# A change to a kernel

A Trainium2 kernel in raw Bass. Each change is traced through the code before it is run; then its result is given, and at the end why.

## The inputs

From the reference program:

~~~python
kernel_name = 'mk_macaron_d1_jaxref_r8_b28879'
_drawn_inputs = setup_inputs
def setup_inputs(seed: int=0):
    np.random.seed(seed)
    _w = jnp.asarray
    def _L0_attn_setup():
        import jax, jax.numpy as jnp
        import numpy as np
        D_MODEL = 256
        D_HEAD = 128
        N_HEADS = 16
        D_LATENT = 64
        B = 2
        S = 256
        key = jax.random.key(seed)
        ks = jax.random.split(key, 6)
        sc = 0.02
        return {'x': jax.random.normal(ks[0], (B, S, D_MODEL), jnp.float32), 'W_down': jax.random.normal(ks[1], (D_LATENT, D_MODEL), jnp.float32) * sc, 'W_uk': jax.random.normal(ks[2], (N_HEADS * D_HEAD, D_LATENT), jnp.float32) * sc, 'W_uv': jax.random.normal(ks[3], (N_HEADS * D_HEAD, D_LATENT), jnp.float32) * sc, 'W_q': jax.random.normal(ks[4], (N_HEADS * D_HEAD, D_MODEL), jnp.float32) * sc, 'W_o': jax.random.normal(ks[5], (D_MODEL, N_HEADS * D_HEAD), jnp.float32) * sc}
    _L0_attn_in = _L0_attn_setup()
    def _L0_ffn_setup():
        import jax, jax.numpy as jnp
        import numpy as np
        import math
        NUM_EXPERTS = 12
        TOP_K = 2
        CAP_FACTOR = 1.25
        key = jax.random.key(seed)
        k0, k1, k2, k3, k4 = jax.random.split(key, 5)
        B, S, H, F = (4, 512, 256, 32)
        hidden_states = jax.random.normal(k0, (B, S, H), jnp.float32)
        gate_w = jax.random.normal(k1, (NUM_EXPERTS, H), jnp.float32) * 0.02
        w1 = jax.random.normal(k2, (NUM_EXPERTS, F, H), jnp.float32) * 0.02
        w2 = jax.random.normal(k3, (NUM_EXPERTS, H, F), jnp.float32) * 0.02
        w3 = jax.random.normal(k4, (NUM_EXPERTS, F, H), jnp.float32) * 0.02
        return dict(hidden_states=hidden_states, gate_w=gate_w, w1=w1, w2=w2, w3=w3)
    _L0_ffn_in = _L0_ffn_setup()
    _d = {'L0_attn_x': _L0_attn_in['x'], 'L0_attn_W_down': _L0_attn_in['W_down'], 'L0_attn_W_uk': _L0_attn_in['W_uk'], 'L0_attn_W_uv': _L0_attn_in['W_uv'], 'L0_attn_W_q': _L0_attn_in['W_q'], 'L0_attn_W_o': _L0_attn_in['W_o'], 'L0_ffn_gate_w': _L0_ffn_in['gate_w'], 'L0_ffn_w1': _L0_ffn_in['w1'], 'L0_ffn_w2': _L0_ffn_in['w2'], 'L0_ffn_w3': _L0_ffn_in['w3']}
    _x0 = _d['L0_attn_x']
    _d['L0_attn_x'] = jax.random.normal(jax.random.fold_in(jax.random.key(seed), 1), (2, 512, 256), dtype=_x0.dtype)
    del _x0
    return _d
def setup_inputs(seed=0):
    import zlib
    import numpy as np
    out = dict(_drawn_inputs(seed))
    spreads = {}
    factors = {'L0_attn_W_down': 7.206,
     'L0_attn_W_uk': 8.0,
     'L0_attn_W_uv': 6.324,
     'L0_attn_W_q': 8.0,
     'L0_attn_W_o': 6.436,
     'L0_ffn_gate_w': 8.0,
     'L0_ffn_w1': 8.0,
     'L0_ffn_w2': 8.0,
     'L0_ffn_w3': 8.0}
    for name, (base, spread) in spreads.items():
        noise = np.random.default_rng([zlib.crc32(name.encode()), seed]).standard_normal(out[name].shape)
        drawn = base * np.exp(spread * noise) if base else spread * noise
        out[name] = jnp.asarray(drawn.astype(out[name].dtype))
    for name, factor in factors.items():
        out[name] = (out[name] * factor).astype(out[name].dtype)
    return out
~~~

## The kernel

This version passes the check below. Parts that the changes do not touch are left out, as marked.

~~~python
import concourse.bass as bass
from concourse import mybir
from contextlib import ExitStack
def bass_macaron_moe_mla_moe(
    nc: bass.Bass,
    x_in: bass.AP,
    W_down: bass.AP,
    W_uk: bass.AP,
    W_uv: bass.AP,
    W_q: bass.AP,
    W_o: bass.AP,
    gate_w: bass.AP,
    w1: bass.AP,
    w2: bass.AP,
    w3: bass.AP,
    out: bass.AP,
):
    F32 = mybir.dt.float32
    BF16 = mybir.dt.bfloat16
    FP16 = mybir.dt.float16
    I32 = mybir.dt.int32
    ALU = mybir.AluOpType
    ACT = mybir.ActivationFunctionType
    AX = mybir.AxisListType
    P = 128
    B, SEQ, D = x_in.shape
    T = B * SEQ
    NB = T // P
    SB = SEQ // P
    DC = D // P
    HALF = T // 2
    HB = HALF // P
    E, F, _ = w1.shape
    EF = E * F
    FC = EF // P
    EPC = P // F
    CAP = -(-T * 5 // (E * 4))
    LAT = W_down.shape[0]
    H = W_uk.shape[0] // P
    NP = H // 2
    SCALE = 1.0 / float(P) ** 0.5
    EPS = 1e-5
    HUGE = 1.5e38
    HEAD_UNITS = [[(0, 2, 0), (0, 0, 3 * P)], [(0, 3, 0)], [(0, 1, 0), (1, 1, 2 * P)],
                  [(1, 2, 0), (1, 0, 3 * P)], [(1, 3, 0)]]
    HU = len(HEAD_UNITS)
    UNITS = 2 * HU
    SEQ_DONE = {2: 0, 4: 1}
    SCORE_BANK = [0, 1, 2, 0, 1, 2, 0, 1, 2, 1]
    HELD_BY = [-4, -1, -2, 0, 1, 2, 3, 4, 5, 7]
    x_d = x_in.rearrange("b s d -> (b s) d").rearrange("(n p) d -> p n d", p=P)
    out_d = out.rearrange("b s d -> (b s) d").rearrange("(n p) d -> p n d", p=P)
    ctx = ExitStack()
    with ctx:
        def sb(name, shape, dt):
            return ctx.enter_context(nc.sbuf_tensor(name, shape, dt))
        def sem(name):
            return ctx.enter_context(nc.semaphore(name))
# ... lines 59 to 61 left out
        onesb = sb("onesb", [P, P], BF16)
# ... lines 63 to 66 left out
        X = sb("X", [P, NB, D], F32)
        xn = sb("xn", [P, NB, D], F32)
        xT = sb("xT", [P, DC, T], F32)
        xT_hi = sb("xT_hi", [P, DC, T], FP16)
# ... lines 71 to 99 left out
        w3n = sb("w3n", [P, FC, D], F32)
# ... lines 101 to 103 left out
        gateT = sb("gateT", [P, DC, E], F32)
# ... lines 105 to 127 left out
        nmax = sb("nmax", [P, UNITS, 2], F32)
        rsum = sb("rsum", [P, B, SB], F32)
        cst = sb("cst", [P, B, SB, LAT], F32)
        bank = [ctx.enter_context(nc.psum_tensor(f"bank{i}", [P, 512], F32)) for i in range(8)]
        ld = {n: sem(f"ld_{n}") for n in ("x0", "x1", "gate", "w1", "w3", "w2", "wd", "wq", "wuk", "wuv", "wo")}
        consts = sem("consts")
        const_step = sem("const_step")
        var_ready = [sem(f"var_ready{i}") for i in range(3)]
        std_ready = [sem(f"std_ready{i}") for i in range(3)]
        xn_ready = [sem(f"xn_ready{i}") for i in range(3)]
        xT_ps = [sem(f"xT_ps{i}") for i in range(3)]
        xT_32 = [sem(f"xT_32_{i}") for i in range(2)]
        xThi_ready = [sem(f"xThi_ready{i}") for i in range(3)]
        xTlo_ready = [sem(f"xTlo_ready{i}") for i in range(3)]
        lg_ps = [sem(f"lg_ps{i}") for i in range(2)]
# ... lines 143 to 150 left out
        z_ready = [sem(f"z_ready{i}") for i in range(2)]
# ... lines 152 to 156 left out
        hTlo_dve = [sem(f"hTlo_dve{i}") for i in range(2)]
        y_ps = [sem(f"y_ps{i}") for i in range(2)]
        x_added = [sem(f"x_added{i}") for i in range(3)]
        w_ps = sem("w_ps")
        w_hi = sem("w_hi")
        w_lo = sem("w_lo")
        m_ps = sem("m_ps")
        m_hi = sem("m_hi")
        m_lo = sem("m_lo")
        woT_ps = sem("woT_ps")
        woT_ready = sem("woT_ready")
        n_ps = sem("n_ps")
        n_hi = sem("n_hi")
# ... lines 170 to 197 left out
        def weight_splits():
            for n, wT in enumerate((w1T, w3T)):
                for c in range(DC):
                    yield bank[2 * n + c][:, 0:EF], [t[:, c, :] for t in wT]
            yield bank[4][:, 0:2 * D], [t[:, 0:2, :].rearrange("p j d -> p (j d)") for t in w2T]
            yield bank[5][:, 0:D], [t[:, 2, :] for t in w2T]
            src = bank[5][:, D:D + DC * LAT].rearrange("p (c l) -> p c l", c=DC)
            yield src.unsqueeze(2).to_broadcast([P, DC, 2, LAT]), [t[:, :, :, :] for t in wdT]
        N_W = 2 * DC + 3
        GATE_AT = D + DC * LAT
        def tokens(t):
            return slice(t * HALF, (t + 1) * HALF)
        def blk(n):
            return slice(n * P, (n + 1) * P)
        def beyond(i, j):
            return isinstance(i, int) and i * UNITS + j >= NP * UNITS
        @block.sync
        def _(sp):
            sp.dma_start(X[:, 0:HB, :], x_d[:, 0:HB, :]).then_inc(ld["x0"], 16)
            sp.dma_start(X[:, HB:NB, :], x_d[:, HB:NB, :]).then_inc(ld["x1"], 16)
            sp.dma_start(gaten[:, :], gate_w).then_inc(ld["gate"], 16)
            for c in range(DC):
                sp.dma_start(w2n[:, c, :].rearrange("p (e f) -> p e f", e=E),
                             w2[:, blk(c), :].rearrange("e p f -> p e f")).then_inc(ld["w2"], 16)
            sp.dma_start(wdn[:, :], W_down).then_inc(ld["wd"], 16)
            sp.dma_start(wq, W_q.rearrange("(h p) d -> p h d", p=P)).then_inc(ld["wq"], 16)
            sp.dma_start(wuk[:, :, :], W_uk.rearrange("(h p) l -> p h l", p=P)).then_inc(ld["wuk"], 16)
            sp.dma_start(wo, W_o.rearrange("(c p) n -> p c n", p=P)).then_inc(ld["wo"], 16)
            sp.dma_start(wuv[:, :, :], W_uv.rearrange("(h p) l -> p h l", p=P)).then_inc(ld["wuv"], 16)
            sp.wait_ge(woT_ready, 8)
            with sp.Fori(0, NP) as i:
                for t in range(2):
                    sp.wait_ge(u_lo, i * 2 + (t + 1))
                    for side in range(2):
                        for part in range(2):
                            sp.dma_start(uc[LAT * part:LAT * (part + 1), bass.ds(i * 2 + side, 1), tokens(t)],
                                         stage[LAT * side:LAT * (side + 1), 0, part:part + 1, tokens(t)]).then_inc(u_moved[t], 16)
            for n in range(NB):
                sp.wait_ge(x_added[2], n + 1)
                sp.dma_start(out_d[:, n, :], X[:, n, :]).then_inc(stored, 16)
            sp.wait_ge(stored, 16 * NB)
        @block.gpsimd
        def _(pool):
            nc.gpsimd.memset(ident[:, :], 0.0)
            nc.gpsimd.memset(tri[:, :], 1.0)
            nc.gpsimd.memset(onesb[:, :], 1.0)
            nc.gpsimd.memset(maskneg[:, :], 0.0)
            nc.gpsimd.memset(sel[:, :, :], 0.0)
            nc.gpsimd.memset(lat[:, :, LAT:LAT + 1], 1.0)
            nc.gpsimd.iota(rank_i[:, :, :], pattern=[[0, NB], [-1, E]], base=E, channel_multiplier=0).then_inc(const_step, 1)
            pool.wait_ge(const_step, 1)
            nc.gpsimd.affine_select(out=ident[:, :], in_=ident[:, :], compare_op=ALU.not_equal, fill=1.0,
                                    base=0, pattern=[[-1, P]], channel_multiplier=1)
            nc.gpsimd.affine_select(out=tri[:, :], in_=tri[:, :], compare_op=ALU.is_ge, fill=0.0,
                                    base=0, pattern=[[1, P]], channel_multiplier=-1)
            nc.gpsimd.affine_select(out=maskneg[:, :], in_=maskneg[:, :], compare_op=ALU.is_ge, fill=-1e30,
                                    base=0, pattern=[[-1, P]], channel_multiplier=1)
            nc.gpsimd.tensor_copy(rank[:, :, :], rank_i[:, :, :])
            nc.gpsimd.affine_select(out=sel[:, :, :], in_=sel[:, :, :], compare_op=ALU.not_equal, fill=1.0,
                                    base=0, pattern=[[EPC, FC], [1, EPC], [0, F]], channel_multiplier=-1).then_inc(const_step, 1)
            pool.wait_ge(const_step, 2)
            nc.gpsimd.tensor_copy(identb[:, :], ident[:, :])
            nc.gpsimd.affine_select(out=sel[:, :, :], in_=sel[:, :, :], compare_op=ALU.not_equal, fill=1.0,
                                    base=E, pattern=[[EPC, FC], [1, EPC], [0, F]], channel_multiplier=-1).then_inc(consts, 1)
            def ffn(L):
                k = 0
                for t in range(2):
                    for c in range(DC):
                        k += 1
                        pool.wait_ge(xThi_ready[2 * L], k)
                        nc.gpsimd.tensor_tensor(xT_lo[:, c, tokens(t)], xT[:, c, tokens(t)], xT_hi[:, c, tokens(t)],
                                                ALU.subtract).then_inc(xTlo_ready[2 * L], 1)
                for s in range(0, 2 * FC, 2):
                    t, j = divmod(s, FC)
                    pool.wait_ge(hThi_ready[L], s + 1)
                    nc.gpsimd.tensor_tensor(hT_lo[:, j, tokens(t)], g[:, j, tokens(t)], hT_hi[:, j, tokens(t)],
                                            ALU.subtract).then_inc(hTlo_pool[L], 1)
            ffn(0)
            pool.wait_ge(n_hi, 4)
            with pool.Fori(0, H - 1) as h:
                for b in range(B):
                    pool.wait_ge(ctx_free, h * B + (B + b + 1))
                    nc.gpsimd.tensor_copy(c_hi[:, SB * b:SB * (b + 1), bass.ts(h, LAT)], cst[:, b, :, :]).then_inc(chi_ready, 1)
                    pool.wait_ge(chi_ready, h * B + (b + 1))
                    nc.gpsimd.tensor_tensor(c_lo[:, SB * b:SB * (b + 1), bass.ts(h, LAT)], cst[:, b, :, :],
                                            c_hi[:, SB * b:SB * (b + 1), bass.ts(h, LAT)], ALU.subtract).then_inc(clo_ready, 1)
            ffn(1)
        @block.scalar
        def _(act):
            act.dma_start(w1n[:, :, :], w1.rearrange("e f d -> (e f) d").rearrange("(j p) d -> p j d", p=P)).then_inc(ld["w1"], 16)
            act.dma_start(w3n[:, :, :], w3.rearrange("e f d -> (e f) d").rearrange("(j p) d -> p j d", p=P)).then_inc(ld["w3"], 16)
            def layernorm_std(i, t):
                act.wait_ge(var_ready[i], t + 1)
                half = slice(t * HB, (t + 1) * HB)
                nc.scalar.activation(std[:, half], ve[:, half], ACT.Sqrt).then_inc(std_ready[i], 1)
            def split_xT(L, t):
                for c in range(DC):
                    act.wait_ge(xT_32[L], DC * t + c + 1)
                    nc.scalar.copy(xT_hi[:, c, tokens(t)], xT[:, c, tokens(t)]).then_inc(xThi_ready[2 * L], 1)
            def ffn(L):
                def copy_h1(s):
                    act.wait_ge(h_ps[L], s + 1)
                    if s >= 2:
                        act.wait_ge(z_ready[L], s - 1)
                    nc.scalar.copy(h1c[:, s % 2, :], bank[2 * (s % 2)][:, :]).then_inc(h1_ready[L], 1)
                def silu(s):
                    t, j = divmod(s, FC)
                    act.wait_ge(z_ready[L], s + 1)
                    nc.scalar.activation(g[:, j, tokens(t)], g[:, j, tokens(t)], ACT.Silu).then_inc(silu_ready[L], 1)
                def split_h(s):
                    t, j = divmod(s, FC)
                    act.wait_ge(hw_ready[L], s + 1)
                    nc.scalar.copy(hT_hi[:, j, tokens(t)], g[:, j, tokens(t)]).then_inc(hThi_ready[L], 1)
                copy_h1(0)
                copy_h1(1)
                split_xT(L, 1)
                silu(0)
                silu(1)
                act.wait_ge(dlt_ready[L], 1)
                nc.scalar.activation(e2[:, :], dlt[:, :], ACT.Exp).then_inc(e2_ready[L], 1)
                for s in range(2, 2 * FC - 1):
                    copy_h1(s)
                    if s > 2:
                        silu(s - 1)
                split_h(0)
                copy_h1(5)
                silu(4)
                split_h(1)
                silu(5)
                for s in range(2, 2 * FC):
                    split_h(s)
            layernorm_std(0, 0)
            for k, (src, dst) in enumerate(weight_splits()):
                act.wait_ge(w_ps, N_W if k >= N_W - 2 else k + 1)
                nc.scalar.copy(dst[0], src).then_inc(w_hi, 1)
                if k == 2 * DC - 1:
                    split_xT(0, 0)
                    layernorm_std(0, 1)
            ffn(0)
            for k in range(4):
                act.wait_ge(m_ps, k + 1)
                c, hg = divmod(k, 2)
                nc.scalar.activation(Mq[0][:, c, 8 * hg:8 * hg + 8, :].rearrange("p h l -> p (h l)"), bank[4 + k][:, :],
                                     ACT.Copy, scale=SCALE).then_inc(m_hi, 1)
            layernorm_std(1, 0)
            layernorm_std(1, 1)
            for k in range(8):
                act.wait_ge(woT_ps, k + 1)
                nc.scalar.copy(woT[:, 2 * k:2 * k + 2, :].rearrange("p h d -> p (h d)"), bank[k % 4][:, :]).then_inc(woT_ready, 1)
            for k in range(2 * DC):
                t, c = divmod(k, DC)
                act.wait_ge(xT_ps[1], k + 1)
                nc.scalar.copy(xT_hi[:, c, tokens(t)], bank[k][:, :]).then_inc(xThi_ready[1], 1)
            def split_queries(i, t):
                if not isinstance(i, int):
                    act.wait_ge(u_moved[t], i * 64)
                act.wait_ge(u_ps, i * 2 + (t + 1))
                nc.scalar.copy(stage[:, 0, 0, tokens(t)], bank[7][:, :]).then_inc(u_hi, 1)
            def exponent(i, j):
                u = j % UNITS
                act.wait_ge(max_ready, i * UNITS + (j + 1))
                for n, (b, q, at) in enumerate(HEAD_UNITS[u % HU]):
                    cols = slice(at, at + P * (q + 1))
                    last = nc.scalar.activation(prob[:, u % 2, cols], bank[SCORE_BANK[u]][:, cols], ACT.Exp,
                                                bias=nmax[:, u, n:n + 1])
                last.then_inc(prob_ready, 1)
            def split(i, j):
                act.wait_ge(pT_ps, i * UNITS + (j + 1))
                nc.scalar.copy(pT_hi[:, j % 2, :], bank[3 + j % 2][:, :]).then_inc(pThi_ready, 1)
            def attention_step(i, j, queries=True):
                if not beyond(i, j + 3):
                    exponent(i, j + 3)
                if queries and j in (1, 3):
                    split_queries(i + 1, j // 2)
                if not beyond(i, j + 2):
                    split(i, j + 2)
            split_queries(0, 0)
            for t in range(2):
                act.wait_ge(lat_ps, t + 1)
                nc.scalar.copy(latT_hi[:, tokens(t)], bank[4 + t][:, :]).then_inc(lat_hi, 1)
            act.wait_ge(lat_ps, 3)
            nc.scalar.copy(lat[:, :, 0:LAT], bank[6][:, :].rearrange("p (n l) -> p n l", n=NB)).then_inc(lat_hi, 1)
            split_queries(0, 1)
            for k in range(4):
                act.wait_ge(n_ps, k + 1)
                nc.scalar.copy(Nv[0][:, 2 * k:2 * k + 2, :].rearrange("p h d -> p (h d)"), bank[k][:, :]).then_inc(n_hi, 1)
            exponent(0, 0)
            exponent(0, 1)
# ... lines 386 to 392 left out
            for j in range(1, UNITS):
                attention_step(NP - 1, j, queries=False)
                if j in (UNITS - 2, UNITS - 1):
                    b = j - (UNITS - 2)
                    act.wait_ge(ctx_free, (H - 1) * B + B + b + 1)
                    nc.scalar.copy(c_hi[:, SB * b:SB * (b + 1), (H - 1) * LAT:H * LAT], cst[:, b, :, :]).then_inc(chi_last, 1)
            def context_hi(r, waited):
                act.wait_ge(cT_ps, waited)
                nc.scalar.copy(stage[:, r, 0, :], bank[2 * r][:, :].bitcast(BF16)).then_inc(cThi_ready, 1)
            context_hi(0, 1)
            with act.Fori(0, NB // 2 - 1) as i:
# ... lines 404 to 411 left out
        def _(dve):
            steps = [0]
            def link(ins):
                steps[0] += 1
                ins.then_inc(dve_step, 1)
                dve.wait_ge(dve_step, steps[0])
            def variances(i, t):
                half = range(HB * t, HB * (t + 1))
                if i == 0:
                    dve.wait_ge(ld[f"x{t}"], 16)
                for n in half:
                    last = nc.vector.bn_stats(st[:, n, :], X[:, n, :])
                link(last)
                for n in half:
                    last = nc.vector.bn_aggr(mv[:, n, :], st[:, n, :])
                link(last)
                nc.vector.tensor_scalar_add(ve[:, HB * t:HB * (t + 1)], mv[:, HB * t:HB * (t + 1), 1], EPS).then_inc(var_ready[i], 1)
            def normalise_tokens(i, t):
                dve.wait_ge(std_ready[i], t + 1)
                link(nc.vector.reciprocal(rstd[:, HB * t:HB * (t + 1)], std[:, HB * t:HB * (t + 1)]))
                for n in range(HB * t, HB * (t + 1)):
                    nc.vector.tensor_scalar(xn[:, n, :], X[:, n, :], mv[:, n, 0:1], rstd[:, n:n + 1],
                                            ALU.subtract, ALU.mult).then_inc(xn_ready[i], 1)
            def copy_xT(L, t):
                for c in range(DC):
                    dve.wait_ge(xT_ps[2 * L], DC * t + c + 1)
                    nc.vector.tensor_copy(xT[:, c, tokens(t)], bank[6 - 2 * t + c][:, :]).then_inc(xT_32[L], 1)
            def split_weights(ks):
                for k, (src, dst) in enumerate(weight_splits()):
                    if k in ks:
                        dve.wait_ge(w_hi, N_W if k >= N_W - 2 else k + 1)
                        nc.vector.tensor_tensor(dst[1], src, dst[0], ALU.subtract).then_inc(w_lo, 1)
            def over_experts(v):
                return v.unsqueeze(2).to_broadcast([P, NB, E])
            def choose(src, k):
                link(nc.vector.reduce_max(top[:, k, :], src, AX.X))
                link(nc.vector.tensor_tensor(eq[:, :, :], src, over_experts(top[:, k, :]), ALU.is_equal))
                link(nc.vector.tensor_tensor(tb[:, :, :], eq[:, :, :], rank[:, :, :], ALU.mult))
                link(nc.vector.reduce_max(tr[:, k, :], tb[:, :, :], AX.X))
                link(nc.vector.tensor_tensor(chosen[:, k, :, :], tb[:, :, :], over_experts(tr[:, k, :]), ALU.is_equal))
            def ffn(L):
                def product(s):
                    t, j = divmod(s, FC)
                    dve.wait_ge(h1_ready[L], s + 1)
                    nc.vector.tensor_tensor(g[:, j, tokens(t)], h1c[:, s % 2, :], bank[2 * (s % 2) + 1][:, :],
                                            ALU.mult).then_inc(z_ready[L], 1)
                def weigh(s):
                    t, j = divmod(s, FC)
                    dve.wait_ge(wexp_ps[L], s + 1)
                    dve.wait_ge(silu_ready[L], s + 1)
                    nc.vector.tensor_tensor(g[:, j, tokens(t)], g[:, j, tokens(t)], bank[5 + 2 * (s % 2)][:, :],
                                            ALU.mult).then_inc(hw_ready[L], 1)
                def split_h(s):
                    t, j = divmod(s, FC)
                    dve.wait_ge(hThi_ready[L], s + 1)
                    nc.vector.tensor_tensor(hT_lo[:, j, tokens(t)], g[:, j, tokens(t)], hT_hi[:, j, tokens(t)],
                                            ALU.subtract).then_inc(hTlo_dve[L], 1)
                product(0)
                product(1)
                dve.wait_ge(lg_ps[L], 1)
                link(nc.vector.tensor_copy(lg[:, :, :], bank[6][:, 0:NB * E].rearrange("p (n e) -> p n e", n=NB)))
                choose(lg[:, :, :], 0)
                link(nc.vector.tensor_scalar(cp[:, :, :], chosen[:, 0, :, :], -0.5, -2.0 * HUGE, ALU.add, ALU.mult))
                link(nc.vector.tensor_tensor(l2[:, :, :], lg[:, :, :], cp[:, :, :], ALU.min))
                choose(l2[:, :, :], 1)
                nc.vector.tensor_tensor(dlt[:, :], top[:, 1, :], top[:, 0, :], ALU.subtract).then_inc(dlt_ready[L], 1)
                dve.wait_ge(dlt_ready[L], 1)
                product(2)
                dve.wait_ge(e2_ready[L], 1)
                link(nc.vector.tensor_scalar_add(den[:, :], e2[:, :], 1.0))
                link(nc.vector.reciprocal(rec[:, :], den[:, :]))
                nc.vector.tensor_scalar(rw[:, 0, :], rec[:, :], 0.5, None, ALU.mult)
                link(nc.vector.scalar_tensor_tensor(out=rw[:, 1, :], in0=rec[:, :], scalar=0.5, in1=e2[:, :],
                                                    op0=ALU.mult, op1=ALU.mult))
# ... lines 486 to 491 left out
                    last = nc.vector.tensor_tensor(kept[:, k, :, :], kept[:, k, :, :], over_experts(rw[:, k, :]), ALU.mult)
                link(last)
                link(nc.vector.tensor_tensor(wgt[:, :, :], kept[:, 0, :, :], kept[:, 1, :, :], ALU.add))
                link(nc.vector.tensor_copy(wgt_hl[:, :, 0, :], wgt[:, :, :]))
                nc.vector.tensor_tensor(wgt_hl[:, :, 1, :], wgt[:, :, :], wgt_hl[:, :, 0, :],
                                        ALU.subtract).then_inc(wgt_ready[L], 1)
                product(3)
                dve.wait_ge(wgtT_ps[L], 1)
                nc.vector.tensor_copy(wgtT[:, :], bank[6][0:2 * E, :].bitcast(BF16)).then_inc(wgtT_ready[L], 1)
                product(4)
                weigh(0)
                weigh(1)
                product(5)
                weigh(2)
                split_h(1)
                weigh(3)
                weigh(4)
                split_h(3)
                weigh(5)
                split_h(5)
                for n in range(NB):
                    dve.wait_ge(y_ps[L], n + 1)
                    nc.vector.tensor_tensor(X[:, n, :], X[:, n, :], bank[n % 4][:, 0:D], ALU.add).then_inc(x_added[2 * L], 1)
                dve.wait_ge(x_added[2 * L], NB)
            variances(0, 0)
            normalise_tokens(0, 0)
            split_weights(range(2 * DC))
            copy_xT(0, 0)
            variances(0, 1)
            normalise_tokens(0, 1)
            split_weights(range(2 * DC, N_W))
            nc.vector.tensor_copy(gateT[:, :, :], bank[5][:, GATE_AT:GATE_AT + DC * E].rearrange("p (c e) -> p c e", c=DC)).then_inc(w_lo, 1)
            copy_xT(0, 1)
            dve.wait_ge(consts, 1)
            ffn(0)
            variances(1, 0)
            variances(1, 1)
            for k in range(4):
                dve.wait_ge(m_hi, k + 1)
# ... lines 531 to 536 left out
            for k in range(2 * DC):
                t, c = divmod(k, DC)
                dve.wait_ge(xThi_ready[1], k + 1)
                nc.vector.tensor_tensor(xT_lo[:, c, tokens(t)], bank[k][:, :], xT_hi[:, c, tokens(t)],
                                        ALU.subtract).then_inc(xTlo_ready[1], 1)
            def split_queries(i, t):
                dve.wait_ge(u_hi, i * 2 + (t + 1))
                nc.vector.tensor_tensor(stage[:, 0, 1, tokens(t)], bank[7][:, :], stage[:, 0, 0, tokens(t)],
                                        ALU.subtract).then_inc(u_lo, 1)
            def row_max(i, j):
                u = j % UNITS
                dve.wait_ge(s_ps, i * UNITS + (j + 1))
                parts = HEAD_UNITS[u % HU]
                src = bank[SCORE_BANK[u]]
                if len({q for _, q, _ in parts}) == 1:
                    last = nc.vector.tensor_reduce(nmax[:, u, 0:len(parts)], src[:, :].rearrange("p (a n) -> p a n", a=len(parts)),
                                                   AX.X, ALU.max, negate=True)
                else:
                    for n, (b, q, at) in enumerate(parts):
                        last = nc.vector.tensor_reduce(nmax[:, u, n:n + 1], src[:, at:at + P * (q + 1)], AX.X, ALU.max, negate=True)
                last.then_inc(max_ready, 1)
            def split(i, j):
                dve.wait_ge(pThi_ready, i * UNITS + (j + 1))
                nc.vector.tensor_tensor(pT_lo[:, j % 2, :], bank[3 + j % 2][:, :], pT_hi[:, j % 2, :],
                                        ALU.subtract).then_inc(pTlo_ready, 1)
            def normalise(i, side, b):
                src = bank[5 + b][:, 0:SB * (LAT + 1)].rearrange("p (q l) -> p q l", q=SB)
                dve.wait_ge(ctx_ps, i * (2 * B) + (side * B + b + 1))
                nc.vector.reciprocal(rsum[:, b, :], src[:, :, LAT]).then_inc(rsum_ready, 1)
                dve.wait_ge(clo_ready, i * (2 * B) + (side * B + 1 + b))
                dve.wait_ge(rsum_ready, i * (2 * B) + (side * B + b + 1))
                nc.vector.tensor_tensor(cst[:, b, :, :], src[:, :, 0:LAT],
                                        rsum[:, b, :].unsqueeze(2).to_broadcast([P, SB, LAT]), ALU.mult).then_inc(ctx_free, 1)
            def attention_step(i, j, queries=True):
                if not beyond(i, j + 1):
                    split(i, j + 1)
                if queries and j in (1, 3):
                    split_queries(i + 1, j // 2)
                if not beyond(i, j + 4):
                    row_max(i, j + 4)
                side, unit = divmod(j - 1, HU)
                if j and unit in SEQ_DONE:
                    normalise(i, side, SEQ_DONE[unit])
# ... lines 580 to 607 left out
            def context_lo(r, waited):
                dve.wait_ge(cThi_ready, waited)
                nc.vector.tensor_copy(stage[:, r, 1, :], bank[2 * r + 1][:, :].bitcast(BF16)).then_inc(cTlo_ready, 1)
            def add_attention(r, n, waited):
                dve.wait_ge(attn_ps, waited)
                nc.vector.tensor_tensor(X[:, bass.ds(n, 1), :], X[:, bass.ds(n, 1), :],
                                        bank[4 + r][:, 0:D].unsqueeze(1), ALU.add).then_inc(x_added[1], 1)
            context_lo(0, 1)
            with dve.Fori(0, NB // 2 - 1) as i:
# ... lines 617 to 619 left out
                add_attention(1, i * 2 + 1, i * 2 + 2)
            dve.wait_ge(x_added[1], NB - 2)
            variances(2, 0)
            context_lo(1, NB)
            add_attention(0, NB - 2, NB - 1)
            normalise_tokens(2, 0)
            copy_xT(1, 0)
            add_attention(1, NB - 1, NB)
            dve.wait_ge(x_added[1], NB)
            variances(2, 1)
            normalise_tokens(2, 1)
            copy_xT(1, 1)
            ffn(1)
        @block.tensor
        def _(pe):
            mm = nc.tensor.matmul
            def split_product(dst, left, right, K, start=True, stop=True):
                terms = [(0, 0, k) for k in range(K)] + [(0, 1, k) for k in range(K)] + [(1, 0, k) for k in range(K)]
                for n, (a, b, k) in enumerate(terms):
                    last = mm(dst, left(k)[a], right(k)[b], start=start and n == 0, stop=stop and n == len(terms) - 1)
                return last
            def transpose_xn(i, t, banks):
                pe.wait_ge(xn_ready[i], HB * (t + 1))
                for c in range(DC):
                    for n in range(HB):
                        last = nc.tensor.transpose(bank[banks + c][:, blk(n)], xn[:, HB * t + n, blk(c)], ident[:, :])
                    last.then_inc(xT_ps[i], 1)
            def ffn(L):
                def hidden(s, between=()):
                    t, j = divmod(s, FC)
                    done = 0
                    between = list(between)
                    pe.wait_ge(xThi_ready[2 * L], DC * (t + 1))
                    if s >= 2:
                        pe.wait_ge(z_ready[L], s - 1)
                    for part, wparts in ((0, (0, 1)), (1, (0,))):
                        if part:
                            pe.wait_ge(xTlo_ready[2 * L], DC * (t + 1))
                        for n, wT in enumerate((w1T, w3T)):
                            for w in wparts:
                                for k in range(DC):
                                    last = mm(bank[2 * (s % 2) + n][:, :], wT[w][:, k, blk(j)], (xT_hi, xT_lo)[part][:, k, tokens(t)],
                                              start=(part == 0 and w == 0 and k == 0), stop=(part == 1 and k == DC - 1))
                                    done += 1
                                    if between and between[0][0] == done:
                                        between.pop(0)[1]()
                    last.then_inc(h_ps[L], 1)
                def spread(s):
                    t, j = divmod(s, FC)
                    if s >= 2:
                        pe.wait_ge(hw_ready[L], s - 1)
                    mm(bank[5 + 2 * (s % 2)][:, :], sel[:, j, :], wgtT[:, tokens(t)], start=True, stop=True).then_inc(wexp_ps[L], 1)
                if L == 0:
                    pe.wait_ge(w_lo, 2 * DC)
                hidden(0)
                hidden(1)
                if L == 0:
                    pe.wait_ge(w_lo, N_W + 1)
                else:
                    pe.wait_ge(x_added[1], NB)
                transpose_xn(2 * L, 1, 4)
                for t in range(2):
                    pe.wait_ge(xT_32[L], DC * (t + 1))
                    for n in range(HB * t, HB * (t + 1)):
                        for c in range(DC):
                            last = mm(bank[6][:, n * E:(n + 1) * E], xT[:, c, blk(n)], gateT[:, c, :], start=(c == 0), stop=(c == DC - 1))
                last.then_inc(lg_ps[L], 1)
                def positions():
                    pe.wait_ge(dlt_ready[L], 1)
                    picks = chosen[:, :, :, :].rearrange("p s n e -> p (s n e)")
                    G = 2 * NB
                    mm(bank[5][:, 0:G * E], tri[:, :], picks, start=True, stop=False)
                    for k in range(1, G):
                        last = mm(bank[5][:, k * E:G * E], onesb[:, :], picks[:, 0:(G - k) * E], start=False, stop=(k == G - 1))
                    last.then_inc(pos_ps[L], 1)
                def transpose_weights():
                    pe.wait_ge(wgt_ready[L], 1)
                    for n in range(NB):
                        last = nc.tensor.transpose(bank[6][0:2 * E, :].bitcast(BF16)[:, blk(n)],
                                                   wgt_hl[:, n, :, :].rearrange("p a e -> p (a e)"), identb[:, :])
                    last.then_inc(wgtT_ps[L], 1)
                def first_spreads():
                    pe.wait_ge(wgtT_ready[L], 1)
                    spread(0)
                    spread(1)
                hidden(2)
                hidden(3, [(6, positions)])
                hidden(4, [(4, transpose_weights)])
                hidden(5, [(4, first_spreads)])
                for s in range(2, 2 * FC):
                    spread(s)
                pe.wait_ge(z_ready[L], 2 * FC)
                for n in range(NB):
                    t = n // HB
                    pe.wait_ge(hThi_ready[L], FC * (t + 1))
                    if n >= 4:
                        pe.wait_ge(x_added[2 * L], n - 3)
                    for part, wparts in ((0, (0, 1)), (1, (0,))):
                        if part:
                            pe.wait_ge(hTlo_pool[L], (2, 3)[t])
                            pe.wait_ge(hTlo_dve[L], (1, 3)[t])
                        for w in wparts:
                            for k in range(FC):
                                last = mm(bank[n % 4][:, 0:D], (hT_hi, hT_lo)[part][:, k, blk(n)], w2T[w][:, k, :],
                                          start=(part == 0 and w == 0 and k == 0), stop=(part == 1 and k == FC - 1))
                    last.then_inc(y_ps[L], 1)
            pe.wait_ge(consts, 1)
            for n, (wn, key) in enumerate(((w1n, "w1"), (w3n, "w3"))):
                pe.wait_ge(ld[key], 16)
                for c in range(DC):
                    for j in range(FC):
                        last = nc.tensor.transpose(bank[2 * n + c][:, blk(j)], wn[:, j, blk(c)], ident[:, :])
                    last.then_inc(w_ps, 1)
            transpose_xn(0, 0, 6)
            pe.wait_ge(ld["w2"], 16 * DC)
            for j in range(FC):
                for c in range(DC):
                    at = (j % 2) * D + c * P
                    last = nc.tensor.transpose(bank[4 + j // 2][:, at:at + P], w2n[:, c, blk(j)], ident[:, :])
                if j >= 1:
                    last.then_inc(w_ps, 1)
            pe.wait_ge(ld["gate"], 16)
            pe.wait_ge(ld["wd"], 16)
            for c in range(DC):
                nc.tensor.transpose(bank[5][:, GATE_AT + c * E:GATE_AT + (c + 1) * E], gaten[:, blk(c)], ident[0:E, 0:E])
# ... lines 745 to 747 left out
            ffn(0)
            pe.wait_ge(ld["wq"], 16)
            pe.wait_ge(ld["wuk"], 16)
            for k in range(4):
                c, hg = divmod(k, 2)
                for h in range(8):
                    last = mm(bank[4 + k][:, LAT * h:LAT * (h + 1)], wq[:, 8 * hg + h, blk(c)], wuk[:, 8 * hg + h, :], start=True, stop=True)
                last.then_inc(m_ps, 1)
            pe.wait_ge(x_added[0], NB)
            pe.wait_ge(ld["wo"], 16)
            for k in range(8):
                if k >= 4:
# ... lines 760 to 768 left out
            def queries(i, t):
                if not (isinstance(i, int) and t == 0):
                    pe.wait_ge(u_lo, i * 2 + t)
                split_product(bank[7][:, :],
                              lambda k: [m[:, k, bass.ds(i * 2, 2), :].rearrange("p h l -> p (h l)") for m in Mq],
                              lambda k: [xT_hi[:, k, tokens(t)], xT_lo[:, k, tokens(t)]], DC).then_inc(u_ps, 1)
# ... lines 775 to 791 left out
            def transposes(i, j):
                pe.wait_ge(prob_ready, i * UNITS + (j + 1))
                if not (isinstance(i, int) and i == 0 and j < 2):
                    pe.wait_ge(pTlo_ready, i * UNITS + (j - 1))
                for k in range(SB):
                    last = nc.tensor.transpose(bank[3 + j % 2][:, blk(k)], prob[:, j % 2, blk(k)], ident[:, :])
                last.then_inc(pT_ps, 1)
# ... lines 799 to 813 left out
            def attention_step(i, j, with_queries=True):
                if not beyond(i, j + 4):
                    scores(i, j + 4)
                if with_queries and j in (1, 3):
                    queries(i + 1, j // 2)
                context(i, j)
                if not beyond(i, j + 2):
                    transposes(i, j + 2)
# ... lines 822 to 856 left out
            def transpose_context(r, n):
                for part, src in enumerate((c_hi, c_lo)):
                    for k in range(NP):
                        last = nc.tensor.transpose(bank[2 * r + part][:, :].bitcast(BF16)[:, blk(k)], src[:, n, blk(k)], identb[:, :])
                last.then_inc(cT_ps, 1)
            def project(r, waited):
                pe.wait_ge(cTlo_ready, waited)
                split_product(bank[4 + r][:, 0:D],
                              lambda k: [stage[:, r, part, blk(k)] for part in range(2)],
                              lambda k: [m[:, k, :] for m in Nv], NP).then_inc(attn_ps, 1)
# ... lines 867 to 877 left out
_INS = ['L0_attn_x', 'L0_attn_W_down', 'L0_attn_W_uk', 'L0_attn_W_uv', 'L0_attn_W_q', 'L0_attn_W_o',
        'L0_ffn_gate_w', 'L0_ffn_w1', 'L0_ffn_w2', 'L0_ffn_w3']
_OUTS = [((2, 512, 256), 'float32')]
def kernel(**inputs):
# ... lines 882 to 887 left out
    for name in _INS:
        a = _np.ascontiguousarray(inputs[name])
        arrays[f"in_{name}_dram"] = a
        args.append(nc.dram_tensor(f"in_{name}_dram", a.shape, _mybir.dt.from_np(a.dtype), kind="ExternalInput").ap())
    for i, (shape, dtype) in enumerate(_OUTS):
        dt = _mybir.dt.from_np(_np.dtype(dtype))
        args.append(nc.dram_tensor(f"out_{i}_dram", shape, dt, kind="ExternalOutput").ap())
# ... lines 895 to 899 left out
~~~

## The check

Each version is built for the chip and then run in the instruction-level simulator with its race detector on. The run must end, and the outputs must be finite and agree with the reference within bounds. A version can fail by a data race, a semaphore race, a deadlock, NaN or inf, wrong values, a read of memory that it has not written, or a refusal by the build. The simulator fills memory that was never written with NaN and refuses most reads of bytes that still belong to an earlier tile. The race detector takes semaphore waits and drains, with what follows from them, as order. Queue order serves between TensorE's matmuls and transposes, except in the row-tile case below; on another engine it does not order a compute instruction's write after an earlier compute instruction's read, whatever the distance. It also counts as data races, when nothing orders them, two engines on one PSUM bank and 32-partition quadrant, reads included; two matmuls from different row tiles of one tiling mode into one bank and quadrant; and two Pool instructions in which different Q7 cores both read or both write the same 16 partitions, the cores being counted from each operand's start partition. A wait on an engine's compute instruction covers its earlier compute instructions. Most reads of SBUF or PSUM bytes last written under another tensor's name are refused, padding included.

## Change 1, to the kernel above

~~~diff
--- before.py
+++ after.py
@@ -131,6 +131,7 @@
         bank = [ctx.enter_context(nc.psum_tensor(f"bank{i}", [P, 512], F32)) for i in range(8)]
         ld = {n: sem(f"ld_{n}") for n in ("x0", "x1", "gate", "w1", "w3", "w2", "wd", "wq", "wuk", "wuv", "wo")}
         consts = sem("consts")
+        ones_ready = sem("ones_ready")
         const_step = sem("const_step")
         var_ready = [sem(f"var_ready{i}") for i in range(3)]
         std_ready = [sem(f"std_ready{i}") for i in range(3)]
@@ -160,6 +161,7 @@
         w_ps = sem("w_ps")
         w_hi = sem("w_hi")
         w_lo = sem("w_lo")
+        gateT_ready = sem("gateT_ready")
         m_ps = sem("m_ps")
         m_hi = sem("m_hi")
         m_lo = sem("m_lo")
@@ -213,8 +215,8 @@
             return isinstance(i, int) and i * UNITS + j >= NP * UNITS
         @block.sync
         def _(sp):
-            sp.dma_start(X[:, 0:HB, :], x_d[:, 0:HB, :]).then_inc(ld["x0"], 16)
-            sp.dma_start(X[:, HB:NB, :], x_d[:, HB:NB, :]).then_inc(ld["x1"], 16)
+            sp.dma_start(X[:, 0:HB // 2, :], x_d[:, 0:HB // 2, :]).then_inc(ld["x0"], 16)
+            sp.dma_start(w3n[:, :, :], w3.rearrange("e f d -> (e f) d").rearrange("(j p) d -> p j d", p=P)).then_inc(ld["w3"], 16)
             sp.dma_start(gaten[:, :], gate_w).then_inc(ld["gate"], 16)
             for c in range(DC):
                 sp.dma_start(w2n[:, c, :].rearrange("p (e f) -> p e f", e=E),
@@ -238,9 +240,9 @@
             sp.wait_ge(stored, 16 * NB)
         @block.gpsimd
         def _(pool):
+            nc.gpsimd.memset(onesb[:, :], 1.0).then_inc(ones_ready, 1)
             nc.gpsimd.memset(ident[:, :], 0.0)
             nc.gpsimd.memset(tri[:, :], 1.0)
-            nc.gpsimd.memset(onesb[:, :], 1.0)
             nc.gpsimd.memset(maskneg[:, :], 0.0)
             nc.gpsimd.memset(sel[:, :, :], 0.0)
             nc.gpsimd.memset(lat[:, :, LAT:LAT + 1], 1.0)
@@ -264,10 +266,10 @@
                 for t in range(2):
                     for c in range(DC):
                         k += 1
-                        pool.wait_ge(xThi_ready[2 * L], k)
+                        pool.wait_ge(xThi_ready[2 * L] if t else xT_32[L], k)
                         nc.gpsimd.tensor_tensor(xT_lo[:, c, tokens(t)], xT[:, c, tokens(t)], xT_hi[:, c, tokens(t)],
                                                 ALU.subtract).then_inc(xTlo_ready[2 * L], 1)
-                for s in range(0, 2 * FC, 2):
+                for s in (0, 1, 3):
                     t, j = divmod(s, FC)
                     pool.wait_ge(hThi_ready[L], s + 1)
                     nc.gpsimd.tensor_tensor(hT_lo[:, j, tokens(t)], g[:, j, tokens(t)], hT_hi[:, j, tokens(t)],
@@ -284,16 +286,20 @@
             ffn(1)
         @block.scalar
         def _(act):
+            act.dma_start(X[:, HB // 2:HB, :], x_d[:, HB // 2:HB, :]).then_inc(ld["x0"], 16)
             act.dma_start(w1n[:, :, :], w1.rearrange("e f d -> (e f) d").rearrange("(j p) d -> p j d", p=P)).then_inc(ld["w1"], 16)
-            act.dma_start(w3n[:, :, :], w3.rearrange("e f d -> (e f) d").rearrange("(j p) d -> p j d", p=P)).then_inc(ld["w3"], 16)
+            act.dma_start(X[:, HB:NB, :], x_d[:, HB:NB, :]).then_inc(ld["x1"], 16)
             def layernorm_std(i, t):
                 act.wait_ge(var_ready[i], t + 1)
                 half = slice(t * HB, (t + 1) * HB)
                 nc.scalar.activation(std[:, half], ve[:, half], ACT.Sqrt).then_inc(std_ready[i], 1)
             def split_xT(L, t):
                 for c in range(DC):
-                    act.wait_ge(xT_32[L], DC * t + c + 1)
-                    nc.scalar.copy(xT_hi[:, c, tokens(t)], xT[:, c, tokens(t)]).then_inc(xThi_ready[2 * L], 1)
+                    act.wait_ge(xT_32[L] if t else xT_ps[2 * L], DC * t + c + 1)
+                    nc.scalar.copy(xT_hi[:, c, tokens(t)], xT[:, c, tokens(t)] if t else bank[6 + c][:, :]).then_inc(xThi_ready[2 * L], 1)
+                if t == 0:
+                    for c in range(DC):
+                        nc.scalar.copy(xT[:, c, tokens(t)], bank[6 + c][:, :]).then_inc(xT_32[L], 1)
             def ffn(L):
                 def copy_h1(s):
                     act.wait_ge(h_ps[L], s + 1)
@@ -315,16 +321,18 @@
                 silu(1)
                 act.wait_ge(dlt_ready[L], 1)
                 nc.scalar.activation(e2[:, :], dlt[:, :], ACT.Exp).then_inc(e2_ready[L], 1)
-                for s in range(2, 2 * FC - 1):
-                    copy_h1(s)
-                    if s > 2:
-                        silu(s - 1)
+                copy_h1(2)
+                copy_h1(3)
+                silu(2)
+                silu(3)
                 split_h(0)
+                split_h(1)
+                copy_h1(4)
+                silu(4)
+                split_h(2)
                 copy_h1(5)
-                silu(4)
-                split_h(1)
                 silu(5)
-                for s in range(2, 2 * FC):
+                for s in range(3, 2 * FC):
                     split_h(s)
             layernorm_std(0, 0)
             for k, (src, dst) in enumerate(weight_splits()):
@@ -332,7 +340,8 @@
                 nc.scalar.copy(dst[0], src).then_inc(w_hi, 1)
                 if k == 2 * DC - 1:
                     split_xT(0, 0)
-                    layernorm_std(0, 1)
+            nc.scalar.copy(gateT[:, :, :], bank[5][:, GATE_AT:GATE_AT + DC * E].rearrange("p (c e) -> p c e", c=DC)).then_inc(gateT_ready, 1)
+            layernorm_std(0, 1)
             ffn(0)
             for k in range(4):
                 act.wait_ge(m_ps, k + 1)
@@ -418,7 +427,7 @@
             def variances(i, t):
                 half = range(HB * t, HB * (t + 1))
                 if i == 0:
-                    dve.wait_ge(ld[f"x{t}"], 16)
+                    dve.wait_ge(ld[f"x{t}"], 16 * (2 - t))
                 for n in half:
                     last = nc.vector.bn_stats(st[:, n, :], X[:, n, :])
                 link(last)
@@ -432,10 +441,10 @@
                 for n in range(HB * t, HB * (t + 1)):
                     nc.vector.tensor_scalar(xn[:, n, :], X[:, n, :], mv[:, n, 0:1], rstd[:, n:n + 1],
                                             ALU.subtract, ALU.mult).then_inc(xn_ready[i], 1)
-            def copy_xT(L, t):
+            def copy_xT(L):
                 for c in range(DC):
-                    dve.wait_ge(xT_ps[2 * L], DC * t + c + 1)
-                    nc.vector.tensor_copy(xT[:, c, tokens(t)], bank[6 - 2 * t + c][:, :]).then_inc(xT_32[L], 1)
+                    dve.wait_ge(xT_ps[2 * L], DC + c + 1)
+                    nc.vector.tensor_copy(xT[:, c, tokens(1)], bank[4 + c][:, :]).then_inc(xT_32[L], 1)
             def split_weights(ks):
                 for k, (src, dst) in enumerate(weight_splits()):
                     if k in ks:
@@ -476,7 +485,6 @@
                 choose(l2[:, :, :], 1)
                 nc.vector.tensor_tensor(dlt[:, :], top[:, 1, :], top[:, 0, :], ALU.subtract).then_inc(dlt_ready[L], 1)
                 dve.wait_ge(dlt_ready[L], 1)
-                product(2)
                 dve.wait_ge(e2_ready[L], 1)
                 link(nc.vector.tensor_scalar_add(den[:, :], e2[:, :], 1.0))
                 link(nc.vector.reciprocal(rec[:, :], den[:, :]))
@@ -495,19 +503,20 @@
                 link(nc.vector.tensor_copy(wgt_hl[:, :, 0, :], wgt[:, :, :]))
                 nc.vector.tensor_tensor(wgt_hl[:, :, 1, :], wgt[:, :, :], wgt_hl[:, :, 0, :],
                                         ALU.subtract).then_inc(wgt_ready[L], 1)
-                product(3)
+                product(2)
                 dve.wait_ge(wgtT_ps[L], 1)
                 nc.vector.tensor_copy(wgtT[:, :], bank[6][0:2 * E, :].bitcast(BF16)).then_inc(wgtT_ready[L], 1)
-                product(4)
+                product(3)
                 weigh(0)
                 weigh(1)
+                product(4)
+                weigh(2)
+                weigh(3)
+                split_h(2)
                 product(5)
-                weigh(2)
-                split_h(1)
-                weigh(3)
                 weigh(4)
-                split_h(3)
                 weigh(5)
+                split_h(4)
                 split_h(5)
                 for n in range(NB):
                     dve.wait_ge(y_ps[L], n + 1)
@@ -516,12 +525,10 @@
             variances(0, 0)
             normalise_tokens(0, 0)
             split_weights(range(2 * DC))
-            copy_xT(0, 0)
             variances(0, 1)
+            split_weights(range(2 * DC, N_W))
             normalise_tokens(0, 1)
-            split_weights(range(2 * DC, N_W))
-            nc.vector.tensor_copy(gateT[:, :, :], bank[5][:, GATE_AT:GATE_AT + DC * E].rearrange("p (c e) -> p c e", c=DC)).then_inc(w_lo, 1)
-            copy_xT(0, 1)
+            copy_xT(0)
             dve.wait_ge(consts, 1)
             ffn(0)
             variances(1, 0)
@@ -623,12 +630,11 @@
             context_lo(1, NB)
             add_attention(0, NB - 2, NB - 1)
             normalise_tokens(2, 0)
-            copy_xT(1, 0)
             add_attention(1, NB - 1, NB)
             dve.wait_ge(x_added[1], NB)
             variances(2, 1)
             normalise_tokens(2, 1)
-            copy_xT(1, 1)
+            copy_xT(1)
             ffn(1)
         @block.tensor
         def _(pe):
@@ -671,19 +677,24 @@
                     mm(bank[5 + 2 * (s % 2)][:, :], sel[:, j, :], wgtT[:, tokens(t)], start=True, stop=True).then_inc(wexp_ps[L], 1)
                 if L == 0:
                     pe.wait_ge(w_lo, 2 * DC)
+                def logits(n):
+                    if n % HB == 0:
+                        pe.wait_ge(xT_32[L], DC * (n // HB + 1))
+                    for c in range(DC):
+                        last = mm(bank[6][:, n * E:(n + 1) * E], xT[:, c, blk(n)], gateT[:, c, :], start=(c == 0), stop=(c == DC - 1))
+                    if n == NB - 1:
+                        last.then_inc(lg_ps[L], 1)
+                def second_half():
+                    if L == 0:
+                        pe.wait_ge(gateT_ready, 1)
+                        pe.wait_ge(w_lo, N_W)
+                    else:
+                        pe.wait_ge(x_added[1], NB)
+                    transpose_xn(2 * L, 1, 4)
                 hidden(0)
-                hidden(1)
-                if L == 0:
-                    pe.wait_ge(w_lo, N_W + 1)
-                else:
-                    pe.wait_ge(x_added[1], NB)
-                transpose_xn(2 * L, 1, 4)
-                for t in range(2):
-                    pe.wait_ge(xT_32[L], DC * (t + 1))
-                    for n in range(HB * t, HB * (t + 1)):
-                        for c in range(DC):
-                            last = mm(bank[6][:, n * E:(n + 1) * E], xT[:, c, blk(n)], gateT[:, c, :], start=(c == 0), stop=(c == DC - 1))
-                last.then_inc(lg_ps[L], 1)
+                hidden(1, [(6, second_half)] + [(6 + 1 + n, lambda n=n: logits(n)) for n in range(HB)])
+                for n in range(HB, NB):
+                    logits(n)
                 def positions():
                     pe.wait_ge(dlt_ready[L], 1)
                     picks = chosen[:, :, :, :].rearrange("p s n e -> p (s n e)")
@@ -698,19 +709,20 @@
                         last = nc.tensor.transpose(bank[6][0:2 * E, :].bitcast(BF16)[:, blk(n)],
                                                    wgt_hl[:, n, :, :].rearrange("p a e -> p (a e)"), identb[:, :])
                     last.then_inc(wgtT_ps[L], 1)
-                def first_spreads():
+                def spreads(*chunks):
                     pe.wait_ge(wgtT_ready[L], 1)
-                    spread(0)
-                    spread(1)
+                    for s in chunks:
+                        spread(s)
                 hidden(2)
-                hidden(3, [(6, positions)])
-                hidden(4, [(4, transpose_weights)])
-                hidden(5, [(4, first_spreads)])
-                for s in range(2, 2 * FC):
-                    spread(s)
-                pe.wait_ge(z_ready[L], 2 * FC)
+                hidden(3, [(6, positions), (12, transpose_weights)])
+                hidden(4, [(6, lambda: spreads(0, 1))])
+                hidden(5, [(4, lambda: spreads(2, 3))])
+                spread(4)
                 for n in range(NB):
                     t = n // HB
+                    if n == 2:
+                        spread(5)
+                        pe.wait_ge(z_ready[L], 2 * FC)
                     pe.wait_ge(hThi_ready[L], FC * (t + 1))
                     if n >= 4:
                         pe.wait_ge(x_added[2 * L], n - 3)
@@ -723,7 +735,10 @@
                                 last = mm(bank[n % 4][:, 0:D], (hT_hi, hT_lo)[part][:, k, blk(n)], w2T[w][:, k, :],
                                           start=(part == 0 and w == 0 and k == 0), stop=(part == 1 and k == FC - 1))
                     last.then_inc(y_ps[L], 1)
-            pe.wait_ge(consts, 1)
+            pe.wait_ge(ones_ready, 1)
+            for _ in range(12):
+                mm(bank[7][:, :], onesb[:, :], onesb[:, :].unsqueeze(1).to_broadcast([P, 512 // P, P]), start=True, stop=True)
+            pe.wait_ge(const_step, 2)
             for n, (wn, key) in enumerate(((w1n, "w1"), (w3n, "w3"))):
                 pe.wait_ge(ld[key], 16)
                 for c in range(DC):
~~~

### Trace

1. Hunks in order.
 - New semaphores `ones_ready` and `gateT_ready`.
 - SP loads X blocks 0:2 and w3n. ACT loads X blocks 2:4 (also on `ld["x0"]`), w1n, and X 4:8.
 - Pool: the onesb memset moves first and increments `ones_ready`. Pool's `ffn` waits `xT_32` for t=0, and splits chunks 0, 1, 3 instead of 0, 2, 4.
 - ACT `split_xT` for t=0 reads banks 6 and 7 directly and also writes xT. The ACT `ffn` order changes. ACT copies gateT from bank 5, and `layernorm_std(0, 1)` moves later.
 - DVE: `variances` waits 32 for x0; `copy_xT` keeps only t=1; `product`, `weigh` and `split_h` are reordered; the gateT copy is removed.
 - PE: the second-half transposes and first logits go inside `hidden(1)`; spreads and positions move; twelve warm-up matmuls go to bank 7; the start wait becomes `const_step` 2.

2. Loads. Sizes: NB=8, HB=4, DC=2, FC=3, E=12, D=256. `ld["x0"]` gets 16 from SP and 16 from ACT, and DVE waits `16 * (2 - t)` = 32 for t=0. Only the full total releases it, so both pieces have landed. x1 waits 16 from one DMA. w3 and w1 each keep one increment of 16 and PE's wait of 16. All of these are closed by the totals.

3. Constants. PE starts its transposes at `const_step` 2. That increment sits on the first `affine_select` of sel, which follows the one on ident, so ident is covered. identb and the second sel pass come after it. PE first reads identb after `wgt_ready`, and DVE reaches that only past `dve.wait_ge(consts, 1)`. sel (after `wgtT_ready`) and tri (after `dlt_ready`) follow the same wait.

4. Warm-up. onesb is written before `ones_ready`, and PE waits for 1. Each matmul streams 4 x 128 = 512 bf16 columns into one 2 KiB bank with `start=True`. The operands are both bf16 in SBUF, and the output is fp32 PSUM. The moving operand is 3-D against a 2-D output; the element counts agree at 512. Bank 7 is next written by `transpose_xn(0, 0, 6)` on the same engine, also a full overwrite before ACT reads it.

5. `split_xT` t=0. ACT waits `xT_ps` 1 and 2 and writes xT_hi twice, then xT twice, taking `xT_32` to 2. Pool waits `xT_32` 1 and 2. The first increment already follows both xT_hi copies on ACT, so both inputs of each subtraction are covered. DVE no longer reads banks 6 and 7 for this half. Logits write bank 6 only after `xT_32` >= 2, which covers ACT's reads of bank 6.

6. Can DVE's increments of `xT_32` meet a wait meant for ACT's? For L=0, DVE waits `xT_ps` 3, which PE raises after `pe.wait_ge(gateT_ready, 1)`. ACT's gateT copy is behind both xT copies, so DVE's increments come third and fourth. For L=1, PE needs `xn_ready[2]` 8, hence `std_ready[2]` 2 from ACT. ACT's order of `split_xT(1, 0)` and `layernorm_std(2, 1)` lies in left-out lines, so this stays undetermined.

7. gateT, written by ACT. The source is `bank[5][:, GATE_AT:GATE_AT + DC * E]`, with GATE_AT = 256 + 128 = 384, so columns 384 to 407 over 128 partitions. PE's gate transposes are printed before left-out lines that hold the wd part and its `w_ps` increment. ACT has waited `w_ps` N_W = 2*2+3 = 7, the same reach DVE had through `w_hi`. Who else is on bank 5 at that time?

8. `weight_splits` k=5 reads `bank[5][:, 0:D]`, and k=6 reads `bank[5][:, D:D + DC * LAT]`. ACT runs `nc.scalar.copy(dst[0], src).then_inc(w_hi, 1)` for k=0..6, so `w_hi` is 7 when the k=6 copy completes. ACT's next instruction is the gateT copy from bank 5, with no wait between. DVE, after `variances(0, 1)`, runs `split_weights(range(2 * DC, N_W))`. For k=5 it waits `N_W if k >= N_W - 2`, that is `w_hi` >= 7, then reads bank 5 in a subtract. k=6 does so again.

9. Does anything order the gateT copy against those two subtracts? From ACT to DVE, `w_hi` 7 precedes the gateT copy and does not cover it, and DVE never waits on `gateT_ready`. From DVE to ACT, a wait on `w_lo` 7 would be needed, or anything after it. ACT's waits up to the copy are `var_ready[0]` 1, `w_ps` and `xT_ps[0]`, none of which lies behind `w_lo` 6 or 7. PE waits both `gateT_ready` and `w_lo` N_W, which orders only PE after the two. The columns differ, but bank and quadrants are the same. The Trainium skill's PSUM page reports that a ScalarE read with a VectorE read of one bank and quadrant collides even at disjoint columns. The check counts such reads as a data race. In the old code both the subtracts and the gateT copy were on DVE, after all of ACT's reads, so the removed placement carried this separation.

10. Bank 4 for comparison. ACT copies k=4 and raises `w_hi` to 5; DVE waits 5 and reads bank 4 alone. That pair is ordered, as are k=0..3. Only bank 5 is affected.

11. `hidden(1)` interleaving. It has 8 + 4 = 12 matmuls. `second_half` fires at 6, and logits 0..3 at 7..10. Banks 4 and 5 are written after `gateT_ready` and `w_lo` 7; banks 2 and 3 keep their own group. DVE's `copy_xT(0)` reads banks 4 and 5 after PE's transposes. ACT `split_xT` t=1 waits `xT_32` 3 and 4 and reads SBUF. No cycle appears: `layernorm_std(0, 1)` needs only `var_ready` 2, which DVE gives before its weight splits.

12. The `ffn` order, checked for a cycle. `wgt_ready` comes before `product(2)`, and the weight transposes sit at matmul 12 of `hidden(3)`, which of `z_ready` needs only 2. `hidden(4)` needs `z_ready` 3 from `product(2)`, and spreads 0 and 1 follow `wgtT_ready`. `weigh(0)` and `weigh(1)` release ACT's `split_h(0)` and `split_h(1)`, then `copy_h1(4)`. `product(4)` then has its input. `hidden(5)` needs `z_ready` 4, and its spreads 2 and 3 feed `weigh(2)` and `weigh(3)`. ACT `split_h(2)` precedes `copy_h1(5)`, and DVE's `split_h(2)` precedes `product(5)`, so the orders match. Spread 5 follows output blocks 0 and 1, which need `hThi_ready` 3, pool 2 and dve 1, all available before `weigh(5)`.

13. Split counts. Pool does 0, 1, 3 and DVE 2, 4, 5. First half: pool 2, dve 1. Second half: pool 3, dve 3. The PE waits `(2, 3)[t]` and `(1, 3)[t]` match. Output blocks 0 and 1 on banks 0 and 1 need `copy_h1(4)` and `product(4)` finished. `hThi_ready` 3 follows `silu(4)`, which waited `z_ready` 5, so that is ordered. Banks 2 and 3 wait `z_ready` 6.

14. Weighing. The schedule of `ffn`, the loads and the constants hold on the printed lines; the L=1 order of `xT_32` rests on hidden lines. The bank 5 pair in steps 8 and 9 is unordered on every schedule and occurs in the first stage of the kernel, before either `ffn`. The values themselves would probably be right in the simulator. The forecast is a data race reported on PSUM bank 5, between ACT's gateT copy and DVE's weight subtraction.

Verdict before the run: it fails with a data race (chance of passing: 4 in 100).

### Result

The version failed with a data race.

~~~text
PsumBankConflict: PSUM bank conflict (core 0): DVE READ(bank5) and the earlier Activation READ(bank5) both use PSUM bank 5, partitions 0-31, and nothing orders them: the earlier instruction is Activation instruction #16 and engine DVE is only synchronized with Activation instructions through #15.
Prior Instruction I-274 : ACT TensorCopy out=[dt.float32@gateT_set:[[24, 128], [1, 24]]] in=[dt.float32@bank5_set+384:[[512, 128], [1, 24]]]  update:S[gateT_ready]++1
Current Instruction I-641 : DVE TensorTensor wait:S[w_hi]>=7 out=[dt.bfloat16@w2T_lo_set+512:[[768, 128], [1, 256]]] in=[dt.float32@bank5_set:[[512, 128], [1, 256]], dt.bfloat16@w2T_hi_set+512:[[768, 128], [1, 256]]] op=AluOpType.subtract  update:S[w_lo]++1
~~~

## Trying a fix

Steps 8 and 9 found it: Activation instruction #16 is the `gateT` copy, one past #15, the last that `w_hi` >= 7 covers for DVE's k=5 subtract. Moved ahead of the k=6 copy, it falls under that same wait, which also serves the k=6 subtract.

~~~diff
--- before.py
+++ after.py
@@ -341,5 +341,6 @@
                 if k == 2 * DC - 1:
                     split_xT(0, 0)
-            nc.scalar.copy(gateT[:, :, :], bank[5][:, GATE_AT:GATE_AT + DC * E].rearrange("p (c e) -> p c e", c=DC)).then_inc(gateT_ready, 1)
+                if k == N_W - 2:
+                    nc.scalar.copy(gateT[:, :, :], bank[5][:, GATE_AT:GATE_AT + DC * E].rearrange("p (c e) -> p c e", c=DC)).then_inc(gateT_ready, 1)
             layernorm_std(0, 1)
             ffn(0)
~~~

The copy still follows ACT's wait for `w_ps` 7, and the k=6 copy's seventh `w_hi` increment now comes after it, so both DVE reads of bank 5 are ordered. No count changes and no wait is added. For L=1, PE reaches the second half only after `xTlo_ready[2]` 2, hence after `xT_32[1]` 2, so step 6's doubt closes too. The remaining risk is a fault in left-out lines or later stages that this conflict hid. Chance of passing: 88 in 100.

The patched version passed the check.

The pass confirms that the seventh `w_hi` increment, now after the gateT copy, orders it before both DVE subtracts (the patched version was not run on a chip). The patch cures the fault and keeps the copy on ACT. ACT's k=6 copy, and the two subtracts with it, now come behind that copy. A `gateT_ready` wait on DVE before the k=5 subtract would also do.

## Why change 1 failed

The rule comes from the check: accesses by two engines to one PSUM bank and quadrant need an order, reads included, whatever the columns. Before the change, DVE's own queue held the subtracts and the gateT copy, behind every ACT read of that bank in this stage.

A chip would be harmed when the two reads overlap: the Trainium skill's PSUM page reports that ScalarE and VectorE reads of one bank and quadrant raise `PSUM_COLLISION` and mostly return wrong data, disjoint columns included (not run for this kernel).

The trace in hindsight. Steps 8 and 9 decided it. Two side remarks are wrong, without effect on the finding. Step 1 says that positions move, but `(6, positions)` in `hidden(3)` is unchanged; it is the weight transposes that move. Step 11 puts `var_ready` 2 before DVE's weight splits, but `variances(0, 1)` comes after the first four splits and before the last three; there is still no cycle. The recounts hold: N_W = 7, GATE_AT = 384, 12 matmuls in `hidden(1)`, Pool 3 and DVE 3 splits per `ffn`. Steps 6 and 14 left the L=1 order of `xT_32` to left-out lines, but a printed wait settles it: `hidden(0)` waits `xTlo_ready[2 * L]` 2, and Pool raises that only after `xT_32[L]` 2. The patched version's pass also settles step 4's 3-D moving operand and step 12's absence of a cycle, as far as the simulator goes. Step 7 rested in part on left-out `w_ps` lines.

To carry over. When a PSUM access moves to another engine, list every other engine's access to that bank and quadrant, whatever the columns, and check that each pair is ordered one way or the other. Where the moved instruction is to come first, the wait must cover that instruction itself and not just the one before it on its queue.
